# A change to a kernel

A Trainium2 kernel in raw Bass. Each change is traced through the code before it is run; then its result is given, and at the end why.

## The inputs

From the reference program:

~~~python
kernel_name = 'mk_adaln_d2_jaxref_r4_6d753e'
~~~

The reference program's inputs, by name, type and shape:

~~~text
L0_attn_X: float32 [2, 2048, 256]
L0_attn_W_q: float32 [256, 256]
L0_attn_W_k: float32 [256, 256]
L0_attn_W_v: float32 [256, 256]
L0_attn_W_o: float32 [256, 256]
L0_ffn_gate_w: float32 [8, 256]
L0_ffn_expert_w: float32 [8, 256, 256]
L0_c: float32 [2, 256]
L0_wmod: float32 [256, 1536]
L1_attn_key: float32 [512, 4, 256]
L1_attn_value: float32 [512, 4, 256]
L1_attn_u_w: float32 [512, 256]
L1_attn_u_b: float32 [512]
L1_attn_v_w: float32 [512, 256]
L1_attn_v_b: float32 [512]
L1_attn_o_w: float32 [256, 512]
L1_attn_o_b: float32 [256]
L1_attn_pos: float32 [8, 511]
L1_attn_zero: float32 [8, 1]
L1_attn_neg: float32 [8, 511]
L1_ffn_ln_w: float32 [256]
L1_ffn_Wg: float32 [256, 8]
L1_ffn_bg: float32 [8]
L1_ffn_W1a: float32 [8, 256, 1024]
L1_ffn_b1a: float32 [8, 1024]
L1_ffn_W1b: float32 [8, 256, 1024]
L1_ffn_b1b: float32 [8, 1024]
L1_ffn_W2: float32 [8, 1024, 256]
L1_ffn_b2: float32 [8, 256]
L1_c: float32 [2, 256]
L1_wmod: float32 [256, 1536]
~~~

## The kernel

This version passes the check below. Parts that the changes do not touch are left out, as marked.

~~~python
from contextlib import ExitStack
import numpy as np
import concourse.bass as bass
from concourse import mybir
F32 = mybir.dt.float32
BF16 = mybir.dt.bfloat16
I32 = mybir.dt.int32
U32 = mybir.dt.uint32
F32R = mybir.dt.float32r
ACT = mybir.ActivationFunctionType
ALU = mybir.AluOpType
AX = mybir.AxisListType
# ... lines 13 to 16 left out
CH = 512
TPC = CH // P
NCH = NTOK // CH
CPS = T // CH
NT = NTOK // P
H0, DH = 16, 16
HG = 4
NS = B * H0 // HG
JT = T // P
VW = 32
SPLIT = 3
Q_PARTS = (0, 0, 1, 1, 0, 2)
K_PARTS = (0, 1, 0, 1, 2, 0)
QROWS = DH * len(Q_PARTS)
# ... lines 31 to 55 left out
    def __init__(self, engine, sem, start=0):
        self.engine, self.sem, self.start, self.n = engine, sem, start, 0
# ... lines 58 to 65 left out
def first(i):
    return isinstance(i, int) and i == 0
def at(i, step, n):
    return slice(i * step, i * step + n) if isinstance(i, int) else bass.ds(i * step, n)
# ... lines 70 to 77 left out
    def sem(self, name):
        taken = self.nc.alloc_semaphore(name)
        Mem.of_stage.append(taken)
        return taken
# ... lines 82 to 166 left out
        for which in (GA, GB):
# ... lines 168 to 207 left out
def load_scores_rows(engine, k, s, qa, ka, loaded, groups=range(len(Q_PARTS))):
    for g in groups:
        qp, kp = Q_PARTS[g], K_PARTS[g]
        for dst, qk, part in ((qa, 0, qp), (ka, 1, kp)):
            src = k.qk_scr[qk, part][s * HG * DH:(s + 1) * HG * DH, :].rearrange("(h d) t -> d h t", h=HG)
# ... lines 213 to 215 left out
def projections(nc, a, k):
    with ExitStack() as stack:
# ... lines 218 to 225 left out
        parts = m.sb("parts", [P, 2, SPLIT, KT, CH], BF16)
# ... lines 227 to 232 left out
        h_ready, turned, hT_high, hT_ready = m.sem("a_h_ready"), m.sem("a_turned"), m.sem("a_hT_high"), m.sem("a_hT_ready")
# ... lines 234 to 239 left out
        NHG = H0 // HG
# ... lines 241 to 249 left out
        def last_chunk(i):
            return isinstance(i, int) and i == NCH - 1
        with nc.Block() as block:
            @block.sync
            def _(sp):
                def store(i):
# ... lines 256 to 258 left out
                    for hg in range(NHG):
                        sp.dma_start(
                            k.v_scr[at(b * NHG + hg, 1, 1), :, at(c, TPC, TPC), :].rearrange("s p u n -> (s p) u n"),
                            va[:, :, HG * hg:HG * hg + HG, :].rearrange("p u h n -> p u (h n)")).then_inc(va_stored, 16)
                    for qk in range(2):
                        sp.wait_ge(last_part, 2 * i + qk + 1)
                        for part in range(SPLIT):
# ... lines 266 to 273 left out
                for qk in range(2):
                    sp.wait_ge(parts_stored[qk], 16 * SPLIT * NCH)
                sp.wait_ge(va_stored, 16 * NHG * NCH)
            @block.gpsimd
            def _(pool):
                def add(i, qk):
                    pool.wait_ge(qk_taken, 4 * i + 2 * qk + 2)
                    if not first(i):
# ... lines 282 to 294 left out
                nc.gpsimd.memset(k.ka0[QROWS:QROWS + SPLIT, :, :], 1.0).then_inc(ones0_set, 1)
# ... lines 296 to 302 left out
            def _(dve):
                def norm(i):
                    c = Count(dve, own, AGGREGATE_STEPS + NORM_STEPS * i)
                    if not first(i):
                        dve.wait_ge(turned, i)
# ... lines 308 to 324 left out
                def chunk(i, par):
                    if not last_chunk(i):
                        norm(i + 1)
                    if first(i):
# ... lines 329 to 345 left out
            def _(act):
                def round_hT(i, par):
                    act.wait_ge(turned, i + 1)
                    nc.scalar.activation(hT[:, par, HI, :, :], p_t[:, :, :], ACT.Copy).then_inc(hT_high, 1)
                def take_v(i):
                    act.wait_ge(v_psum, i + 1)
                    if first(i):
# ... lines 353 to 357 left out
                def split(i, qk):
                    act.wait_ge(rot_ready, 2 * i + qk + 1)
                    if not first(i):
                        act.wait_ge(parts_stored[qk], 16 * SPLIT * i)
# ... lines 362 to 364 left out
                def load_first_stage(third):
                    if third == 0:
                        for qk in range(2):
                            act.wait_ge(parts_stored[qk], 16 * SPLIT * CPS)
# ... lines 369 to 372 left out
                def chunk(i, par):
# ... lines 374 to 376 left out
                    split(i, 0)
                    split(i, 1)
                    if isinstance(i, int) and CPS <= i < CPS + 3:
                        load_first_stage(i - CPS)
                act.wait_ge(w_loaded, 16)
                for cols in columns:
                    nc.scalar.activation(w[:, HI, :, cols], raw[:, :, cols], ACT.Copy).then_inc(w_high, 1)
                round_hT(0, 0)
                for i in range(NCH):
                    chunk(i, i % 2)
            @block.tensor
            def _(pe):
                def turn(i):
                    pe.wait_ge(h_ready, i + 1)
                    if not first(i):
                        pe.wait_ge(hT_ready, i)
                    for kt in range(KT):
                        for u in range(TPC):
                            last = nc.tensor.transpose(p_t[:, kt, u * P:(u + 1) * P], h[:, u, kt * P:(kt + 1) * P],
                                                       k.ident[:, :])
                    last.then_inc(turned, 1)
                def product(i, par, qk):
                    for s in range(2):
                        if not (first(i) and qk == 0):
                            pe.wait_ge(qk_taken, 4 * i + 2 * qk + s - 1)
                        for mb in range(KT):
                            for kt in range(KT):
                                col = (2 * qk + s) * D + mb * P
                                for wp, hp in PRODUCTS:
                                    last = nc.tensor.matmul(p_qk[:, s, mb, :], w[:, wp, kt, col:col + P], hT[:, par, hp, kt, :],
                                                            start=(kt, wp, hp) == (0, HI, HI),
                                                            stop=(kt, wp, hp) == (KT - 1, LO, HI))
                        last.then_inc(qk_psum, 1)
                def chunk(i, par):
                    pe.wait_ge(hT_ready, i + 1)
                    if first(i):
                        pe.wait_ge(w_ready, 3)
                    product(i, par, 0)
                    if not first(i):
                        pe.wait_ge(va_ready, i)
                    for u in range(TPC):
                        for kt in range(KT):
                            for wp, hp in PRODUCTS:
                                last = nc.tensor.matmul(p_v[:, u, :], hT[:, par, hp, kt, u * P:(u + 1) * P],
                                                        w[:, wp, kt, 4 * D:5 * D],
                                                        start=(kt, wp, hp) == (0, HI, HI),
                                                        stop=(kt, wp, hp) == (KT - 1, LO, HI))
                    last.then_inc(v_psum, 1)
                    if not last_chunk(i):
                        turn(i + 1)
                    product(i, par, 1)
                turn(0)
                all_chunks(pe, chunk)
UNITS = sum(TPC * (c + 1) for c in range(CPS))
NBUF = 3
def attention(nc, a, k):
    with ExitStack() as stack:
        m = Mem(nc, stack)
        NPROBS, NSCORES = 3, 3
        qa_rest = m.sb("qa", [P, NBUF - 1, HG, T], BF16)
        ka_rest = m.sb("ka", [P, NBUF - 1, HG, T], BF16)
        va_rest = m.sb("va3", [P, NBUF - 1, JT, HG * VW])
        qa = [k.qa0] + [qa_rest[:, n, :, :] for n in range(NBUF - 1)]
        ka = [k.ka0] + [ka_rest[:, n, :, :] for n in range(NBUF - 1)]
        va = [k.va0] + [va_rest[:, n, :, :] for n in range(NBUF - 1)]
        probs = m.sb("probs", [P, NPROBS, HG, CH])
        tile_max = m.sb("tile_max", [P, HG, TPC, CPS])
        row_max = m.sb("row_max", [P, HG, TPC])
        max_rest = m.sb("max_rest", [P, HG, TPC])
        max_parts = m.sb("max_parts", [P, TPC, SPLIT, HG], BF16)
        max_rows = m.sb("max_rows", [SPLIT * HG, 2, CH], BF16)
        o_sb = m.sb("o_sb", [P, CH])
        recip = m.sb("recip", [P, TPC, HG])
        p_s = m.ps("p_s", [P, NSCORES, CH])
        p_m = m.ps("p_m", [P, 2, 2, CH])
        p_o = m.ps("p_o", [P, CH])
        stage_loaded = k.stage_loaded
        scores_ready, probs_ready, probs_used = m.sem("scores_ready"), m.sem("probs_ready"), m.sem("probs_used")
# ... lines 455 to 461 stand in the diff
        sign, mag = (qa[IDLE][:, n, 0:2 * B * D].bitcast(F32).rearrange("p (b d) -> p b d", b=B) for n in range(2))
        gates_own = m.sem("b_gates_own")
# ... lines 464 to 469 stand in the diff
        assert len(max_units) == NMAX == 2 * len(units)
        diag_no = {}
        for n, (c, j) in enumerate(units):
            if j >= TPC * c:
                diag_no[n] = len(diag_no)
        DIAGS = len(diag_no)
        MAX_LEAD = 22
        MAXIMA = [(2, 1), (1, 0), (1, 0), (1, 0), (2, 1), (1, 2), (2, 1), (1, 0), (2, 0), (2, 0),
                  (2, 0), (1, 1), (1, 0), (2, 0), (2, 1), (1, 0), (2, 1), (1, 1), (1, 1), (2, 0),
                  (2, 1), (1, 0), (1, 0), (1, 1), (2, 1), (1, 1), (1, 1), (1, 0), (1, 0), (2, 1),
                  (1, 0), (2, 1), (1, 2), (2, 1), (1, 0), (2, 1), (1, 1), (1, 1), (1, 1), (1, 0)]
        assert sum(map(sum, MAXIMA)) == NMAX
        TURN_MAXIMA = {5: (2, False), 19: (3, False), 23: (0, True), 31: (1, True)}
        AFTER_O, AFTER_TURN_O = 0, 3
        assert UNITS - MAX_LEAD == 18 and AFTER_TURN_O == TPC - 1
        assert (NS - 2) % NBUF == 0
        def ends_chunk(u):
            c, i, bank, hp = max_units[u]
            return (i, bank, hp) == (TPC - 1, c, HG // 2 - 1)
        def all_stages(engine, stage):
            stage(0, 0, True, 1)
            with engine.Fori(0, (NS - 2) // NBUF) as turn:
                for n in range(1, NBUF + 1):
                    stage(NBUF * turn + n, n % NBUF, True, turn + (n + 1) // NBUF + ((n + 1) % NBUF > 0))
            stage(NS - 1, (NS - 1) % NBUF, False, 0)
        def maxima_of(n, pair, more):
            u0 = 2 * MAX_LEAD + sum(map(sum, MAXIMA[:n])) + (MAXIMA[n][0] if pair else 0)
            return [u for u in range(u0, u0 + MAXIMA[n][pair]) if u < NMAX or more]
        def maxima_turned_at(s, n, more):
            c, following = TURN_MAXIMA.get(n, (None, False))
            if c is None or following and not more:
                return None
            return (s + 1 if following else s), c
        def output_at(s, n):
            c, j = units[n]
            if j != AFTER_TURN_O or not c and first(s):
                return None
            return (s, c - 1) if c else (s - 1, CPS - 1)
        M_ORDER, S_ORDER = [], []
        for n, (c, j) in enumerate(units):
            M_ORDER += [("max", u) for pair in range(2) for u in maxima_of(n, pair, True)]
            S_ORDER += [("exp", HG * n + h) for h in range(HG)]
            if n in TURN_MAXIMA:
                S_ORDER.append(("rows", CPS * TURN_MAXIMA[n][1] + TURN_MAXIMA[n][0]))
            if j == AFTER_TURN_O:
                M_ORDER.append(("out", c - 1))
        M_AT, S_AT = {x: i for i, x in enumerate(M_ORDER)}, {x: i for i, x in enumerate(S_ORDER)}
        assert len(M_ORDER) % 2 == 0
        def m_bank(x):
            return M_AT[x] % 2
        def s_bank(x, buf):
            return (M_SHIFT * buf + S_AT[x]) % NSCORES
        M_SHIFT = len(S_ORDER) % NSCORES
        def wait_m_bank(pe, s, x, more):
            i = M_AT[x] - 2
            if i < 0:
                what, which = M_ORDER[i]
                which -= NMAX if what == "max" else CPS
                if first(s):
                    what, which = "max", 2 * MAX_LEAD + i
            else:
                what, which = M_ORDER[i]
            if first(s) and (what, which) == ("out", -1):
                what, which = M_ORDER[i - 2]
            if not more and what == "max" and which >= NMAX:
                while what == "max" and which >= NMAX:
                    i -= 2
                    what, which = M_ORDER[i]
            if what == "max":
                pe.wait_ge(max_taken, NMAX * s + which + 1)
            else:
                pe.wait_ge(att_ready, CPS * s + which + 2)
        def wait_s_bank(pe, s, x, more):
            i = S_AT[x] - NSCORES
            if i < 0 and first(s):
                if i + NSCORES < 2:
                    pe.wait_ge(max_rows_ready, i + NSCORES + 1)
                return
            if not more and S_ORDER[i][0] == "rows" and S_ORDER[i][1] >= CPS:
                i -= NSCORES
            what, which = S_ORDER[i]
            if what == "rows":
                pe.wait_ge(max_rows_ready, CPS * (s if i >= 0 else s - 1) + which + 1)
            else:
                pe.wait_ge(probs_ready, HG * UNITS * s + which + 1 - (0 if i >= 0 else HG * UNITS))
        with nc.Block(no_gpsimd_drain=True) as block:
            @block.gpsimd
            def _(pool):
                def load(s):
                    if s >= NBUF:
                        pool.wait_ge(probs_used, UNITS * (s - NBUF + 1))
                    load_scores_rows(pool, k, s, qa[s % NBUF], ka[s % NBUF], stage_loaded[s % NBUF])
                    load_values(pool, k, s, va[s % NBUF][:, :, :], stage_loaded[s % NBUF])
                def mask(s, n):
                    c, j = units[n]
                    lo = (j - TPC * c) * P
                    for h in range(HG):
                        pool.wait_ge(probs_ready, HG * (UNITS * s + n) + h + 1)
                        block_ = probs[:, (UNITS * s + n) % NPROBS, h, lo:lo + P]
                        last = nc.gpsimd.affine_select(block_, block_, pattern=[[1, P]], compare_op=ALU.is_ge, fill=0.0, base=0,
                                                       channel_multiplier=-1)
                    last.then_inc(diag_masked, 1)
                for s in range(1, NBUF):
                    load(s)
                for s in range(NS):
                    for n in diag_no:
                        mask(s, n)
                        if diag_no[n] == 2 * TPC - 1:
                            if s == 0:
                                pool.wait_ge(diag_masked, 2 * TPC)
                                for n1 in range(1, NBUF):
                                    nc.gpsimd.memset(ka[n1][QROWS:QROWS + SPLIT, :, :], 1.0).then_inc(ones_set, 1)
                                pool.wait_ge(ones_set, NBUF - 1)
                            elif s + NBUF - 1 < NS:
                                load(s + NBUF - 1)
            @block.sync
            def _(sp):
# ... lines 587 to 598 stand in the diff
                        if turned:
                            place(turned[0], (buf + TURN_MAXIMA[n][1]) % NBUF, turned[1])
                clear_last_stage(sp)
                for c in range(2):
                    place(0, 0, c)
                all_stages(sp, stage)
            @block.tensor
            def _(pe):
                def maximum(s, buf, u, at_bank):
                    c, i, bank, hp = max_units[u]
                    width = CH if bank < c else P * (i + 1)
                    for hh in range(2):
                        hd = 2 * hp + hh
                        q0 = (c * TPC + i) * P
                        last = nc.tensor.matmul(p_m[:, at_bank, hh, 0:width], qa[buf][0:QROWS, hd, q0:q0 + P],
                                                ka[buf][0:QROWS, hd, bank * CH:bank * CH + width],
                                                start=True, stop=bank < c)
                        if bank == c:
                            last = nc.tensor.matmul(p_m[:, at_bank, hh, width - P:width], k.identb[:, :],
                                                    k.masks[:, :], start=False, stop=True)
                    last.then_inc(max_scores, 1)
                def scores(s, buf, n, h, more):
                    c, j = units[n]
                    lo = max(0, j - TPC * c) * P
                    x = ("exp", HG * n + h)
                    wait_s_bank(pe, s, x, more)
                    nc.tensor.matmul(p_s[:, s_bank(x, buf), lo:CH], ka[buf][0:QROWS + SPLIT, h, j * P:(j + 1) * P],
                                     qa[buf][0:QROWS + SPLIT, h, c * CH + lo:(c + 1) * CH],
                                     start=True, stop=True).then_inc(scores_ready, 1)
                def values(s, buf, n):
                    c, j = units[n]
                    lo = max(0, j - TPC * c) * P
                    if n in diag_no:
                        pe.wait_ge(diag_masked, DIAGS * s + diag_no[n] + 1)
                    else:
                        pe.wait_ge(probs_ready, HG * (UNITS * s + n) + HG)
                    if j == 0 and (c or not first(s)):
                        pe.wait_ge(o_taken, CPS * s + c)
                    for h in range(HG):
                        last = nc.tensor.matmul(p_o[VW * h:VW * (h + 1), lo:CH], va[buf][:, j, VW * h:VW * (h + 1)],
                                                probs[:, (buf * UNITS + n) % NPROBS, h, lo:CH], start=j == 0, stop=j == TPC * (c + 1) - 1)
                    last.then_inc(probs_used, 1)
                def turn_maxima(n, at_bank):
                    pe.wait_ge(max_parts_ready, n + 1)
                    rows = p_s[:, at_bank, :].bitcast(BF16)
                    for i in range(TPC):
                        last = nc.tensor.transpose(rows[0:SPLIT * HG, i * P:(i + 1) * P],
                                                   max_parts[:, i, :, :].rearrange("p s h -> p (s h)"), k.identb[:, :])
                    last.then_inc(max_turned, 1)
                def turn_outputs(s, c, at_bank):
                    pe.wait_ge(o_taken, CPS * s + c + 1)
                    for u in range(TPC):
                        last = nc.tensor.transpose(p_m[:, at_bank, 0, u * P:(u + 1) * P], o_sb[:, u * P:(u + 1) * P],
                                                   k.ident[:, :])
                    last.then_inc(o_turned, 1)
                def stage(s, buf, more, loads):
# ... lines 655 to 661 stand in the diff
                            scores(s, buf, n, 2 * pair, more)
                            scores(s, buf, n, 2 * pair + 1, more)
                            if pair:
                                if n:
                                    values(s, buf, n - 1)
                                elif not first(s):
                                    values(s - 1, (buf - 1) % NBUF, UNITS - 1)
                            for u in maxima_of(n, pair, more):
                                if u == NMAX:
                                    pe.wait_ge(stage_loaded[nbuf], 16 * LOADS * loads)
                                wait_m_bank(pe, s, ("max", u), more)
                                if u < NMAX:
                                    maximum(s, buf, u, m_bank(("max", u)))
                                else:
                                    maximum(s + 1, nbuf, u - NMAX, m_bank(("max", u)))
                        turned = maxima_turned_at(s, n, more)
                        if turned:
                            x = ("rows", CPS * TURN_MAXIMA[n][1] + TURN_MAXIMA[n][0])
                            wait_s_bank(pe, s, x, more)
                            turn_maxima(CPS * turned[0] + turned[1], s_bank(x, buf))
                        out = output_at(s, n)
                        if out:
                            x = ("out", c - 1)
                            wait_m_bank(pe, s, x, more)
                            turn_outputs(*out, m_bank(x))
                pe.wait_ge(k.stage0_loaded, 16 * LOADS)
                for u in range(2 * MAX_LEAD):
                    if u >= 2:
                        pe.wait_ge(max_taken, u - 1)
                    maximum(0, 0, u, u % 2)
                    if ends_chunk(u):
                        turn_maxima(max_units[u][0], max_units[u][0])
                all_stages(pe, stage)
                values(NS - 1, (NS - 1) % NBUF, UNITS - 1)
                pe.wait_ge(att_ready, CPS * NS)
                pe.wait_ge(max_taken, NMAX * NS)
                turn_outputs(NS - 1, CPS - 1, 0)
            @block.scalar
            def _(act):
                def exponentials(s, buf, n):
                    c, j = units[n]
                    lo = max(0, j - TPC * c) * P
                    if n >= NPROBS or not first(s):
                        act.wait_ge(probs_used, UNITS * s + n - NPROBS + 1)
                    for h in range(HG):
                        act.wait_ge(scores_ready, HG * (UNITS * s + n) + h + 1)
                        nc.scalar.activation(probs[:, (buf * UNITS + n) % NPROBS, h, lo:CH],
                                             p_s[:, s_bank(("exp", HG * n + h), buf), lo:CH], ACT.Exp,
                                             scale=DH ** -0.5).then_inc(probs_ready, 1)
# ... lines 711 to 720 stand in the diff
                    for n, (c, j) in enumerate(units):
                        exponentials(s, buf, n)
                        if j == AFTER_O and c:
                            take_o(s, c - 1, n - 1)
                        elif j == AFTER_O and not first(s):
                            take_o(s - 1, CPS - 1, UNITS - 1)
# ... lines 727 to 735 stand in the diff
            def _(dve):
                def take_max(s, u, at_bank):
                    c, i, bank, hp = max_units[u]
                    width = CH if bank < c else P * (i + 1)
                    dve.wait_ge(max_scores, NMAX * s + u + 1)
                    nc.vector.tensor_reduce(out=tile_max[:, 2 * hp:2 * hp + 2, i, bank], in_=p_m[:, at_bank, :, 0:width],
                                            op=ALU.max, axis=AX.X).then_inc(max_taken, 1)
                def split_max(s, c):
                    n = CPS * s + c
                    step = Count(dve, own, MAX_OWN * n)
                    dve.wait_ge(max_taken, NMAX * s + sum(ends_chunk(u) * (u + 1) for u in range(NMAX) if max_units[u][0] == c))
                    if not first(n):
                        dve.wait_ge(max_turned, n)
                    part = [max_parts[:, :, q, :].rearrange("p i h -> p h i") for q in range(SPLIT)]
                    step.step(nc.vector.tensor_reduce(out=row_max[:, :, :], in_=tile_max[:, :, :, 0:c + 1],
                                                      op=ALU.max, axis=AX.X))
                    step.step(nc.vector.tensor_scalar(part[0], row_max[:, :, :], -1.0, None, ALU.mult))
                    step.step(nc.vector.scalar_tensor_tensor(out=max_rest[:, :, :], in0=row_max[:, :, :], scalar=-1.0,
                                                             in1=part[0], op0=ALU.mult, op1=ALU.subtract))
                    step.step(nc.vector.tensor_copy(part[1], max_rest[:, :, :]))
                    nc.vector.tensor_tensor(part[2], max_rest[:, :, :], part[1], ALU.subtract).then_inc(max_parts_ready, 1)
                    assert step.n == MAX_OWN
                def divide(s, c, at_bank):
                    n = CPS * s + c
                    b = s // (H0 // HG)
                    dve.wait_ge(o_turned, n + 1)
                    o = p_m[:, at_bank, 0, :].rearrange("p (u h w) -> p u h w", u=TPC, h=HG)
                    nc.vector.reciprocal(recip[:, :, :], o[:, :, :, DH]).then_inc(recip_ready, 1)
                    dve.wait_ge(recip_ready, n + 1)
                    nc.vector.tensor_tensor(
                        k.x[:, at(b * JT + c * TPC, 1, TPC), at(s % (H0 // HG), HG * DH, HG * DH)]
                        .rearrange("p u (h d) -> p u h d", h=HG),
                        o[:, :, :, 0:DH], recip[:, :, :].unsqueeze(3).to_broadcast([P, TPC, HG, DH]),
                        ALU.mult).then_inc(att_ready, 1)
                def stage(s, buf, more, loads):
                    for n, (c, j) in enumerate(units):
                        for pair in range(2):
                            for u in maxima_of(n, pair, more):
                                of, v = (s, u) if u < NMAX else (s + 1, u - NMAX)
                                take_max(of, v, m_bank(("max", u)))
                                if ends_chunk(v):
                                    split_max(of, max_units[v][0])
                        out = output_at(s, n)
                        if out:
                            divide(*out, m_bank(("out", c - 1)))
                nc.vector.memset(recip[:, :, :], 0.0).then_inc(att_ready, 1)
                for u in range(2 * MAX_LEAD):
                    take_max(0, u, u % 2)
                    if ends_chunk(u):
                        split_max(0, max_units[u][0])
                all_stages(dve, stage)
                dve.wait_ge(probs_used, UNITS * (NS - 2) + 1)
                guard_gates(nc, k, Count(dve, gates_own), sign, mag)
                divide(NS - 1, CPS - 1, 0)
class ExpertWeights:
    def __init__(self, nc, m):
        self.raw, self.raw_gate = m.sb("c_raw", [P, KT, E0 * D]), m.sb("c_raw_gate", [P, KT, E0])
        self.w = m.sb("w_expert", [P, 2, KT, E0 * D], F32R)
        self.gate = m.sb("w_gate0", [P, 2, KT, E0], F32R)
        self.iota = m.sb("iota_e", [P, E0])
    def bank(self, x, bank):
        return x[:, :, bank * CH:(bank + 1) * CH]
BANKS = E0 * D // CH
def output_projection(nc, a, k, ew):
    with ExitStack() as stack:
        m = Mem(nc, stack)
        w = m.sb("wo", [P, KT, D])
        xin = m.sb("o_xin", [P, 2, TPC, D])
        still = m.sb("o_still", [P, 2, TPC, D])
        aT = m.sb("o_aT", [P, 2, KT, CH])
        gated = m.sb("o_gated", [P, TPC, D])
        p_t = m.ps("o_pt", [P, 2, KT, CH])
        p_o = m.ps("o_po", [P, 2, TPC, D])
        w_loaded, still_ready = m.sem("o_w_loaded"), m.sem("o_still_ready")
        x_loaded = [m.sem(f"o_x_loaded{n}") for n in range(2)]
        turned, aT_ready, product = m.sem("o_turned_"), m.sem("o_aT_ready"), m.sem("o_product")
        scaled, x1_ready = m.sem("o_scaled"), m.sem("o_x1_ready")
# ... lines 813 to 816 left out
        with nc.Block() as block:
# ... lines 818 to 844 left out
            def _(act):
                def keep(i):
                    if i >= 2:
                        act.wait_ge(turned, i - 1)
                    nc.scalar.activation(still[:, i % 2, :, :], k.x[:, rows_of(i), :], ACT.Copy).then_inc(still_ready, 1)
                def copy(i):
                    act.wait_ge(turned, i + 1)
# ... lines 852 to 868 left out
            def _(pe):
                def turn(i):
# ... lines 871 to 877 left out
                    last.then_inc(turned, 1)
# ... lines 879 to 902 left out
def top1_experts(nc, a, k, ew):
    EPB = E0 // BANKS
    HALF = E0 // 2
    with ExitStack() as stack:
# ... lines 907 to 918 left out
        turned, hT_high, hT_ready, gate_psum = m.sem("c_turned"), m.sem("c_hT_high"), m.sem("c_hT_ready"), m.sem("c_gate_psum")
# ... lines 920 to 932 left out
        with nc.Block() as block:
# ... lines 934 to 937 left out
            def _(pool):
# ... lines 939 to 943 left out
                def tile(t, par, more):
                    if more == 2:
                        scale(t + 2, par)
                    if not first(t):
# ... lines 948 to 952 left out
                    if not first(t):
# ... lines 954 to 961 left out
            def _(act):
                def round_hT(t, par):
                    act.wait_ge(turned, t + 1)
                    nc.scalar.activation(hT[:, par, HI, :, :], p_t[:, :, :], ACT.Copy).then_inc(hT_high, 1)
                def tile(t, par, more):
                    if more:
                        round_hT(t + 1, 1 - par)
                    if not first(t):
# ... lines 970 to 978 left out
            def _(pe):
                def turn(t, par):
                    pe.wait_ge(h_ready, t + 1)
                    if not first(t):
# ... lines 983 to 985 left out
                    last.then_inc(turned, 1)
# ... lines 987 to 992 left out
                def choose(t, par):
                    pe.wait_ge(hT_ready, t + 1)
                    if not first(t):
                        pe.wait_ge(onehot_ready, t)
                    product(p_g[:, :], t, par, lambda part, kt: gate[:, part, kt, :], gate_psum)
                def experts(t, par, bank):
                    if first(t):
# ... lines 1000 to 1016 left out
            def _(dve):
# ... lines 1018 to 1046 left out
                def tile(t, par, more):
# ... lines 1048 to 1059 left out
                    if not first(t):
# ... lines 1061 to 1071 left out
def layer1(nc, a, k):
    with ExitStack() as stack:
# ... lines 1074 to 1131 left out
        turned, copied = m.sem("l_turned"), m.sem("l_copied")
# ... lines 1133 to 1166 left out
        with nc.Block(no_gpsimd_drain=True) as block:
# ... lines 1168 to 1249 left out
            def _(act):
# ... lines 1251 to 1257 left out
                def scale_h(j):
                    act.wait_ge(inv_ready, j + 1)
                    if j >= 2:
                        act.wait_ge(turned, turn_no[1, j - 2] + 1)
# ... lines 1262 to 1276 left out
                def copy(which, j):
                    act.wait_ge(turned, turn_no[which, j] + 1)
# ... lines 1279 to 1342 left out
            def _(pe):
                def turn(which, j):
# ... lines 1345 to 1354 left out
                    last.then_inc(turned, 1)
# ... lines 1356 to 1685 left out
def routed_experts(nc, a, k):
    with ExitStack() as stack:
# ... lines 1688 to 1707 left out
        turned, xT_high, xT_ready = m.sem("f_turned"), m.sem("f_xT_high"), m.sem("f_xT_ready")
# ... lines 1709 to 1731 left out
        with nc.Block(no_gpsimd_drain=True) as block:
            @block.sync
            def _(sp):
                def load(t):
                    size, par = SIZES[t], t % 2
                    if t:
                        sp.wait_ge(turned, t)
# ... lines 1739 to 1764 left out
            def _(pe):
                def turn(t):
# ... lines 1767 to 1773 left out
                    last.then_inc(turned, 1)
# ... lines 1775 to 1814 left out
            def _(act):
                def round_x(t):
                    act.wait_ge(turned, t + 1)
# ... lines 1818 to 1924 left out
                        pool.indirect_dma_start(out=k.y_rows[:, :],
                                                out_offset=bass.IndirectOffsetOnAxis(ap=y_to[:, t % 3, u:u + 1], axis=0),
                                                in_=y[:, u, :], in_offset=None).then_inc(y_stored, 16)
                for t in range(NTILES):
                    for q, (which, n) in enumerate(pieces):
                        if which == 1:
                            pool.wait_ge(w_high, PIECES * t + q + 1)
                            nc.gpsimd.tensor_tensor(piece_part(q, LO), piece_raw(q, t % 2), piece_part(q, HI),
                                                    ALU.subtract).then_inc(w1_ready, 1)
                    if t:
                        scatter(t - 1)
                scatter(NTILES - 1)
                pool.wait_ge(y_stored, 16 * blocks_to[NTILES])
def combine(nc, a, k, out):
    with ExitStack() as stack:
        m = Mem(nc, stack)
        ys = m.sb("g_ys", [P, 2, NT, D])
        res = m.sb("g_res", [P, NT, D])
        loaded, stored = [m.sem(f"g_loaded{i}") for i in range(NCH)], m.sem("g_stored")
        weighed, summed, gated, done = (m.sem("g_" + n) for n in ("weighed", "summed", "gated", "done"))
        def rows_of(i):
            return slice(i * TPC, (i + 1) * TPC)
        with nc.Block() as block:
            @block.sync
            def _(sp):
                for i in range(NCH):
                    for q in range(2):
                        row = q * SECOND + 1 + i * CH
                        sp.dma_start(ys[:, q, rows_of(i), :], k.y_rows[row:row + CH, :].rearrange("(u p) d -> p u d", p=P)
                                     ).then_inc(loaded[i], 16)
                clear_last_stage(sp)
                for i in range(NCH):
                    sp.wait_ge(done, i + 1)
                    sp.dma_start(out[i * CH:(i + 1) * CH, :].rearrange("(u p) d -> p u d", p=P), res[:, rows_of(i), :]
                                 ).then_inc(stored, 16)
                sp.wait_ge(stored, 16 * NCH)
            @block.scalar
            def _(act):
                for i in range(NCH):
                    act.wait_ge(loaded[i], 16 * 2)
                    for t in range(i * TPC, (i + 1) * TPC):
                        nc.scalar.activation(res[:, t, :], ys[:, 0, t, :], ACT.Copy, scale=k.weights[:, 0, t:t + 1]
                                             ).then_inc(weighed, 1)
            @block.vector
            def _(dve):
                for i in range(NCH):
                    rows = res[:, rows_of(i), :]
                    for t in range(i * TPC, (i + 1) * TPC):
                        dve.wait_ge(weighed, t + 1)
                        nc.vector.scalar_tensor_tensor(out=res[:, t, :], in0=ys[:, 1, t, :], scalar=k.weights[:, 1, t:t + 1],
                                                       in1=res[:, t, :], op0=ALU.mult, op1=ALU.add).then_inc(summed, 1)
                    dve.wait_ge(summed, (i + 1) * TPC)
                    nc.vector.tensor_tensor(rows, rows, k.mod(1, i // CPS, GB), ALU.mult).then_inc(gated, 1)
                    dve.wait_ge(gated, i + 1)
                    nc.vector.tensor_tensor(rows, rows, k.x[:, rows_of(i), :], ALU.add).then_inc(done, 1)
class Kept:
    def __init__(self, nc, m):
        self.ident = m.sb("ident", [P, P])
        self.identb = m.sb("identb", [P, P], BF16)
        self.masks = m.sb("masks", [P, P], BF16)
        self.mods = [None, m.sb("mods1", [P, B, 6, D])]
        self.stats = m.sb("stats", [P, NT, 6])
        self.mean, self.ve, self.rstd = m.sb("mean", [P, NT]), m.sb("ve", [P, NT]), m.sb("rstd", [P, NT])
        self.spread, self.neghalf = m.sb("spread", [P, NT]), m.sb("neghalf", [P, NT])
        self.x = m.sb("x", [P, NT, D])
        self.constants_loaded, self.stage0_loaded = m.sem("constants_loaded"), m.sem("stage0_loaded")
        self.y_stored, self.scattered = m.sem("y_stored"), m.sem("x_scattered")
        self.stage_loaded = [m.sem(f"stage_loaded{n}") for n in range(NBUF)]
        self.x_loaded = [m.sem(f"x_loaded{b}") for b in range(B)]
        self.power_set, self.ve_ready, self.rstd_ready = m.sem("power_set"), m.sem("ve_ready"), m.sem("rstd_ready")
        self.scaled, self.x2_ready = m.sem("c_scaled"), m.sem("c_x2_ready")
        self.weights = m.sb("weights", [P, 2, NT])
        self.slots = m.sb("slots", [P, 2, NT], U32)
        self.owners, self.rows = m.sb("owners", [P, NTILES], I32), m.sb("rows", [P, NTILES], I32)
        self.tails = m.sb("tails", [P, E1], I32)
        self.owner_ids = m.sb("owner_ids", [P, NTILES])
        def dram(name, shape, dt=F32):
            return nc.dram_tensor(name, shape, dt, kind="Internal").ap()
# ... lines 2003 to 2009 stand in the diff
        return self.mods[layer][:, at(b, 1, 1), which, :].to_broadcast([P, TPC, D])
    def mod1(self, layer, b, which):
        return self.mods[layer][:, at(b, 1, 1), which, :].rearrange("p o d -> p (o d)")
def end_stage(nc):
    for sem in Mem.cleared:
        nc.release_semaphore(sem)
    Mem.of_stage, Mem.cleared = [], Mem.of_stage
def clear_last_stage(sp):
    for sem in Mem.cleared:
        sp.sem_clear(sem)
def program(nc, a, out):
    Mem.cleared = []
    with ExitStack() as stack:
        m = Mem(nc, stack)
        k = Kept(nc, m)
        Mem.of_stage = []
        with ExitStack() as block0:
            k.mods[0] = Mem(nc, block0).sb("mods0", [P, B, 6, D])
            modulation(nc, a, k)
            end_stage(nc)
            with ExitStack() as first_stage:
                f = Mem(nc, first_stage)
                k.qa0, k.ka0 = f.sb("qa0", [P, HG, T], BF16), f.sb("ka0", [P, HG, T], BF16)
                k.va0 = f.sb("va0", [P, JT, HG * VW])
                projections(nc, a, k)
                end_stage(nc)
                attention(nc, a, k)
                end_stage(nc)
            with ExitStack() as both:
                ew = ExpertWeights(nc, Mem(nc, both))
                output_projection(nc, a, k, ew)
                end_stage(nc)
                top1_experts(nc, a, k, ew)
                end_stage(nc)
        layer1(nc, a, k)
        end_stage(nc)
        routed_experts(nc, a, k)
        end_stage(nc)
        combine(nc, a, k, out)
def lay_out(inputs):
    g = {n: np.asarray(v) for n, v in inputs.items()}
    swap = np.arange(D) ^ 1
    a = {"x": g["L0_attn_X"].reshape(NTOK, D)}
    for n in range(2):
        a[f"cT{n}"] = g[f"L{n}_c"].T.reshape(KT, P, B).transpose(1, 0, 2)
        a[f"wmod{n}"] = g[f"L{n}_wmod"]
    wq, wk, wv = (g[f"L0_attn_W_{c}"] for c in "qkv")
    a["wqkv"] = np.concatenate([wq.T, wq[swap].T, wk.T, wk[swap].T, wv.T], axis=1)
    a["woT"] = g["L0_attn_W_o"].T
    a["expertT"] = g["L0_ffn_expert_w"].transpose(2, 0, 1).reshape(D, E0 * D)
    a["gateT"] = g["L0_ffn_gate_w"].T
    a["iota8"] = np.tile(np.arange(E0, dtype=np.float32) - E0, (P, 1))
    a["w_uv"] = np.concatenate([g["L1_attn_u_w"].T, g["L1_attn_v_w"].T], axis=1)
    a["b_uv"] = np.concatenate([g["L1_attn_u_b"], g["L1_attn_v_b"]]).reshape(2 * FB1, P).T
    a["o_wT"] = g["L1_attn_o_w"].T
    a["o_b"] = g["L1_attn_o_b"]
    heads = np.stack([g["L1_attn_zero"][:, 0], g["L1_attn_pos"][:, 0], g["L1_attn_neg"][:, 0]])
    a["toep"] = np.repeat(heads, F1 // heads.shape[1], axis=1).reshape(3, FB1, P).transpose(2, 0, 1)
    a["ln_w"], a["Wg"], a["bg"] = g["L1_ffn_ln_w"], g["L1_ffn_Wg"], g["L1_ffn_bg"]
    a["W1a"], a["W1b"], a["W2"], a["b2"] = g["L1_ffn_W1a"], g["L1_ffn_W1b"], g["L1_ffn_W2"], g["L1_ffn_b2"]
    b1 = np.concatenate([g["L1_ffn_b1a"], g["L1_ffn_b1b"]], axis=1)
    a["b1"] = b1.reshape(E1, 2 * FB, P).transpose(0, 2, 1)
    a["before"] = np.triu(np.ones((P, P), np.float32), 1)
    a["ones"] = np.ones((P, P), np.float32)
    lin, whole, lone = [], 0, 0
    for size in SIZES:
        lin.append(2 * whole if size == ST else 2 * WHOLE + lone)
        whole, lone = whole + (size == ST), lone + (size == HT)
    experts = np.arange(E1)
    table = np.concatenate([lin, np.multiply(lin, HT), experts * REGION, experts, experts])
    token_no = np.arange(P)[:, None] + np.arange(NT) * P + 1
    a["tile_table"] = np.concatenate([np.tile(table, (P, 1)), token_no], axis=1).astype(np.float32)
    theta = np.power(np.float32(10000.0), np.float32(-2.0) * np.arange(DH // 2, dtype=np.float32) / np.float32(DH))
    angle = (np.arange(T, dtype=np.float32)[:, None] * theta[None, :]).T.repeat(2, axis=0)
    sign = np.where(np.arange(DH) % 2 == 0, -1, 1).astype(np.float32)[:, None]
    a["trig"] = np.stack([np.tile(np.cos(angle), (P // DH, 1)), np.tile(sign * np.sin(angle), (P // DH, 1))], axis=1)
    a["ident"] = np.eye(P, dtype=np.float32)
# ... lines 2087 to 2099 left out
~~~

## The check

Each version is built for the chip and then run in the instruction-level simulator with its race detector on. The run must end, and the outputs must be finite and agree with the reference within bounds. A version can fail by a data race, a semaphore race, a deadlock, NaN or inf, wrong values, a read of memory that it has not written, or a refusal by the build. The simulator fills memory that was never written with NaN and refuses most reads of bytes that still belong to an earlier tile.

## Change 1, to the kernel above

~~~diff
--- before.py
+++ after.py
@@ -455,7 +455,7 @@
         diag_masked = m.sem("diag_masked")
         max_scores, max_taken = m.sem("max_scores"), m.sem("max_taken")
         max_parts_ready, max_turned, max_rows_ready = m.sem("max_parts_ready"), m.sem("max_turned"), m.sem("max_rows_ready")
-        max_stored, max_placed = m.sem("max_stored"), m.sem("max_placed")
+        max_placed = [m.sem(f"max_placed{n}") for n in range(2)]
         o_taken, o_turned, att_ready = m.sem("o_taken"), m.sem("o_turned"), m.sem("att_ready")
         ones_set, own, recip_ready = m.sem("ones_set"), m.sem("b_own"), m.sem("recip_ready")
         IDLE = (NS - 1 + 1) % NBUF
@@ -464,6 +464,7 @@
         LOADS = 2 * len(Q_PARTS) + 1
         NMAX = 2 * UNITS
         MAX_OWN = 4
+        PLACED = 16 * SPLIT
         units = [(c, j) for c in range(CPS) for j in range(TPC * (c + 1))]
         max_units = [(c, i, bank, hp) for c in range(CPS) for i in range(TPC) for bank in range(c + 1)
                      for hp in range(HG // 2)]
@@ -587,12 +588,9 @@
                 def place(s, buf, c):
                     n = CPS * s + c
                     sp.wait_ge(max_rows_ready, n + 1)
-                    sp.dma_start(k.max_scr[c % 2], max_rows[:, c % 2, :]).then_inc(max_stored, 16)
-                    sp.wait_ge(max_stored, 16 * n + 16)
-                    if not first(n):
-                        sp.wait_ge(max_placed, 16 * n)
-                    sp.dma_start(qa[buf][QROWS:QROWS + SPLIT, :, c * CH:(c + 1) * CH],
-                                 k.max_scr[c % 2].rearrange("(o h) t -> o h t", o=SPLIT)).then_inc(max_placed, 16)
+                    for o in range(SPLIT):
+                        sp.dma_start(qa[buf][QROWS + o:QROWS + o + 1, :, c * CH:(c + 1) * CH],
+                                     max_rows[o * HG:(o + 1) * HG, c % 2, :]).then_inc(max_placed[c % 2], 16)
                 def stage(s, buf, more, loads):
                     for n in range(UNITS):
                         turned = maxima_turned_at(s, n, more)
@@ -655,7 +653,7 @@
                     nbuf = (buf + 1) % NBUF
                     for n, (c, j) in enumerate(units):
                         if j == 0:
-                            pe.wait_ge(max_placed, 16 * (CPS * s + c + 1))
+                            pe.wait_ge(max_placed[c % 2], PLACED * (CPS // 2 * s + c // 2 + 1))
                             if c == 0 and not first(s):
                                 pe.wait_ge(ones_set, NBUF - 1)
                         for pair in range(2):
@@ -711,10 +709,10 @@
                 def take_o(s, c, n_last):
                     act.wait_ge(probs_used, UNITS * s + n_last + 1)
                     nc.scalar.activation(o_sb[:, :], p_o[:, :], ACT.Copy).then_inc(o_taken, 1)
-                def take_rows(n, c, at_bank):
-                    act.wait_ge(max_turned, n + 1)
-                    if not (isinstance(n, int) and n < 2):
-                        act.wait_ge(max_stored, 16 * (n - 1))
+                def take_rows(s, c, at_bank):
+                    act.wait_ge(max_turned, CPS * s + c + 1)
+                    if not first(s) or c >= 2:
+                        act.wait_ge(max_placed[c % 2], PLACED * (CPS // 2 * s + c // 2))
                     nc.scalar.activation(max_rows[:, c % 2, :], p_s[:, at_bank, :].bitcast(BF16)[0:SPLIT * HG, 0:CH],
                                          ACT.Copy).then_inc(max_rows_ready, 1)
                 def stage(s, buf, more, loads):
@@ -727,9 +725,9 @@
                         turned = maxima_turned_at(s, n, more)
                         if turned:
                             at_bank = s_bank(("rows", CPS * TURN_MAXIMA[n][1] + TURN_MAXIMA[n][0]), buf)
-                            take_rows(CPS * turned[0] + turned[1], turned[1], at_bank)
+                            take_rows(*turned, at_bank)
                 for c in range(2):
-                    take_rows(c, c, c)
+                    take_rows(0, c, c)
                 all_stages(act, stage)
                 take_o(NS - 1, CPS - 1, UNITS - 1)
             @block.vector
@@ -2003,7 +2001,6 @@
         self.qk_rows = dram("qk_scr", [2 * SPLIT * B * D, T], BF16)
         self.v_scr = dram("v_scr", [NS, P, JT, HG * VW])
         self.x_slots, self.y_rows = dram("x_slots", [NSLOT, SW]), dram("y_rows", [YROWS, D])
-        self.max_scr = dram("max_scr", [2, SPLIT * HG, CH], BF16)
         self.qk_scr = {(qk, part): self.qk_rows[(qk * SPLIT + part) * B * D:(qk * SPLIT + part + 1) * B * D, :]
                        for qk in range(2) for part in range(SPLIT)}
     def mod(self, layer, b, which):
~~~

### Trace

1. The hunks, in order.
 - Semaphores: `max_stored` and the single `max_placed` become a two-element list `max_placed[0..1]`. The count stays at two.
 - New constant `PLACED = 16 * SPLIT` = 48.
 - `place`: the store to `k.max_scr`, its two waits and the load into `qa` become three SBUF-to-SBUF DMAs. They go from `max_rows` to `qa[buf]` rows 96, 97 and 98.
 - PE `stage`: the wait at `j == 0` moves to `max_placed[c % 2]`.
 - `take_rows(s, c, at_bank)`: new signature, with its reuse wait on `max_placed[c % 2]`. Both callers are changed.
 - The DRAM tensor `max_scr` is removed.

2. Sizes. `UNITS - MAX_LEAD == 18` gives UNITS = 40, and `AFTER_TURN_O == TPC - 1` gives TPC = 4. The sum 4·(1+2+3+4) = 40 gives CPS = 4. CH = 512, T = 2048, P = 128, QROWS = 16·6 = 96, SPLIT = 3 and HG = 4. CPS is even, so `CPS // 2` = 2 loses nothing. Chunk units start at n = 0, 4, 12 and 24. Turns fall after n = 5 (chunk 2), 19 (chunk 3), 23 (next stage, chunk 0) and 31 (next stage, chunk 1).

3. Does the new copy move the same bytes? `turn_maxima` packs `"p s h -> p (s h)"`, so row o·4+h of `max_rows` holds part o of head h. The old path viewed the scratch as `"(o h) t -> o h t"` and wrote `qa[96+o, h, c*512+t]`. The new source is `max_rows[o*HG:(o+1)*HG, c % 2, :]`, partitions 4o..4o+3 with 512 elements each. Its destination is partition 96+o, heads 0..3, 512 columns each. In order, source (h, t) meets destination (h, t). For o = 2 the source is partitions 8..11 and the destination is partition 98. The mapping is identical.

4. Are the operands legal? Both ends are SBUF and bf16, so there is no cast on the sync queue. The source takes its partitions from dim 0. The destination has one partition in dim 0, and its head dim steps T elements inside that partition, inside the [HG, T] row. This respects the Trainium skill's SBUF rule that partitions come from dim 0 alone. The destination shape is [1, 4, 512] and the source is [4, 512]. Both hold 2048 elements and differ only by a leading unit dim. Whether the builder compares ranks is not decided by any printed line, and the Trainium skill does not say. It remains a small build risk.

5. Completion counts. By the Trainium skill's DMA page, a DMA posts a total of 16 whatever number of engines it uses, and only the full amount means landed. Here the slowest dims are 4 and 4, so few engines share the data and the rest of the 16 arrives early. All three DMAs of one placement add 48, and every waiter asks for multiples of 48. A partial count from three DMAs cannot reach 48 before all have landed, provided no later placement adds to the same semaphore.

6. Can a later placement add early? Semaphore 0 carries (0,0), (0,2), (1,0), (1,2) and so on. `place(0, 0, 2)` first waits `max_rows_ready` ≥ 3. That increment comes from `take_rows(0, 2)`, which waits `max_placed[0]` ≥ 48·(0+1) = 48. So (0,0) has landed before (0,2) is issued. For (1,0) the ACT wait is 48·2 = 96, after (0,0) and (0,2). For (1,3) on semaphore 1 it is 48·(2+1) = 144, after (0,1), (0,3) and (1,1). For the last, (7,3), it is 48·15 = 720, and the total becomes 768. Placements on one semaphore never overlap.

7. Can PE's wait be passed by the wrong increment?
 - PE at (s, c) waits 48·(2s + c//2 + 1). At (0,0) that is 48. (0,2) cannot begin until PE turns chunk 2 after unit 5, later in PE's own program.
 - At (0,1), unit 4, it is 48 on semaphore 1. (0,3) is turned after unit 19.
 - At (3,2), unit 12, it is 48·8 = 384. The next placement on semaphore 0 is (4,0), turned after unit 23.
 - At (3,3), unit 24, it is 384 on semaphore 1. (4,1) is turned after unit 31.
 - At (7,3) it is 768, the final total. Each wait precedes the next increments on its semaphore.

8. `max_rows` reuse. Half c % 2 is rewritten by ACT only after the placement two before it has landed, by the numbers in step 6. The guard `not first(s) or c >= 2` skips exactly (0,0) and (0,1). The read side has `sp.wait_ge(max_rows_ready, n + 1)` before the DMAs. Both halves are covered.

9. The removed `max_placed >= 16*n` wait serialised placements. May (s,0) and (s,1) now be in flight together? They read different halves of `max_rows`, write different 512-column ranges of `qa`, and post to different semaphores. PE's exp matmuls for chunk c read only columns c·512 to (c+1)·512 of `qa`, so waiting on one semaphore covers them. The `maximum` matmuls read rows 0:96 only.

10. Is overwriting a `qa` buffer still ordered? (s+1, 0) goes to the buffer of stage s-2. The chain is: PE issues and completes the scores of s-2 in program order, turns maxima at unit 23 of s (`max_turned`), then ACT (`max_rows_ready`), then SP. The old write to the same bytes, (s-2, 0), was waited on by PE before those reads. Pool's loads of that buffer fill rows below 96. `sign` and `mag` lie in `qa[2]`, last placed for stage 5. DVE reaches them after stage 6's first `probs_used`, behind PE's waits for those placements.

11. Is there a cycle? SP waits on ACT, ACT on a placement two earlier and on PE's turn, and PE on placements turned earlier. Chunk 0 and chunk 1 placements come from the preamble or the preceding stage, and chunk 2 needs (s,0) and, through PE's turn after unit 5, (s,1). Dependencies always point back. Order on SP matches: (s,2), (s,3), (s+1,0), (s+1,1). ACT's `take_rows` uses the same list.

12. Names and ends. `take_rows(*turned, at_bank)` unpacks (stage, chunk). The threshold forms are still affine in the loop value. `m.sem` registers both new semaphores for clearing. PE waits on (7,2) and (7,3), which closes the last transfers. No printed line still names `max_stored` or `max_scr`.

13. Weighing. No ordering or value fault appears. The riskiest new access is the direct read of `max_rows` against ACT's rewrite. It is closed by `act.wait_ge(max_placed[c % 2], PLACED * (CPS // 2 * s + c // 2))`. The remaining doubt is the unit dim in the DMA shapes, at the build. The forecast is a pass.

Verdict before the run: it passes the check (chance of passing: 88 in 100).

### Result

The version passed the check. It also gave the right result on a Trainium2 chip.

## Why change 1 passed

A near version failed with a semaphore race:

~~~text
SemaphoreRace: PE (I-2966) waits for semaphore $151 max_placed >= 48, which can be met by SP (I-2650) (incremented it to 16), SP (I-2651) (incremented it to 32), SP (I-2652) (incremented it to 48) and also by SP (I-2654) (incremented it to 64), SP (I-2655) (incremented it to 80), SP (I-2656) (incremented it to 96): on hardware the wait may pass after either.
~~~

From that version to this one:

~~~diff
--- before.py
+++ after.py
@@ -456,5 +456,5 @@
         max_scores, max_taken = m.sem("max_scores"), m.sem("max_taken")
         max_parts_ready, max_turned, max_rows_ready = m.sem("max_parts_ready"), m.sem("max_turned"), m.sem("max_rows_ready")
-        max_placed = m.sem("max_placed")
+        max_placed = [m.sem(f"max_placed{n}") for n in range(2)]
         o_taken, o_turned, att_ready = m.sem("o_taken"), m.sem("o_turned"), m.sem("att_ready")
         ones_set, own, recip_ready = m.sem("ones_set"), m.sem("b_own"), m.sem("recip_ready")
@@ -591,5 +591,5 @@
                     for o in range(SPLIT):
                         sp.dma_start(qa[buf][QROWS + o:QROWS + o + 1, :, c * CH:(c + 1) * CH],
-                                     max_rows[o * HG:(o + 1) * HG, c % 2, :]).then_inc(max_placed, 16)
+                                     max_rows[o * HG:(o + 1) * HG, c % 2, :]).then_inc(max_placed[c % 2], 16)
                 def stage(s, buf, more, loads):
                     for n in range(UNITS):
@@ -654,5 +654,5 @@
                     for n, (c, j) in enumerate(units):
                         if j == 0:
-                            pe.wait_ge(max_placed, PLACED * (CPS * s + c + 1))
+                            pe.wait_ge(max_placed[c % 2], PLACED * (CPS // 2 * s + c // 2 + 1))
                             if c == 0 and not first(s):
                                 pe.wait_ge(ones_set, NBUF - 1)
@@ -710,8 +710,8 @@
                     act.wait_ge(probs_used, UNITS * s + n_last + 1)
                     nc.scalar.activation(o_sb[:, :], p_o[:, :], ACT.Copy).then_inc(o_taken, 1)
-                def take_rows(n, c, at_bank):
-                    act.wait_ge(max_turned, n + 1)
-                    if not (isinstance(n, int) and n < 2):
-                        act.wait_ge(max_placed, PLACED * (n - 1))
+                def take_rows(s, c, at_bank):
+                    act.wait_ge(max_turned, CPS * s + c + 1)
+                    if not first(s) or c >= 2:
+                        act.wait_ge(max_placed[c % 2], PLACED * (CPS // 2 * s + c // 2))
                     nc.scalar.activation(max_rows[:, c % 2, :], p_s[:, at_bank, :].bitcast(BF16)[0:SPLIT * HG, 0:CH],
                                          ACT.Copy).then_inc(max_rows_ready, 1)
@@ -726,7 +726,7 @@
                         if turned:
                             at_bank = s_bank(("rows", CPS * TURN_MAXIMA[n][1] + TURN_MAXIMA[n][0]), buf)
-                            take_rows(CPS * turned[0] + turned[1], turned[1], at_bank)
+                            take_rows(*turned, at_bank)
                 for c in range(2):
-                    take_rows(c, c, c)
+                    take_rows(0, c, c)
                 all_stages(act, stage)
                 take_o(NS - 1, CPS - 1, UNITS - 1)
~~~

The easiest place to break it is the preamble. `place(0, 0, 0)` and `place(0, 0, 1)` can be in flight together: `take_rows(0, 0, 0)` and `take_rows(0, 1, 1)` have no `max_placed` wait, and SP no longer waits for a placement to land.

In the near version all six DMAs increment one `max_placed`. The message shows PE's wait for 48 met either by I-2650 to I-2652 or with I-2654 to I-2656. The counts run from 16 to 96, so these are the first six increments: the three DMAs of `place(0, 0, 0)` and the three of `place(0, 0, 1)`. The second three are ordered neither after PE's wait nor after the first three, so the wait may pass after either. The Trainium skill's page on DMA bandwidth and descriptors gives the hardware reason: DMAs in flight that share a semaphore mix their partial completions.

Here `.then_inc(max_placed[c % 2], 16)` puts the two chunks on separate semaphores. Within one parity, `act.wait_ge(max_placed[c % 2], PLACED * (CPS // 2 * s + c // 2))` makes ACT wait for all earlier placements before it produces the rows that SP needs for the next. For (0,2) that is 48, exactly placement (0,0). PE's wait at (0,0) is also 48, and (0,2) is turned only after unit 5, later in PE's program. The same ACT wait protects each half of `max_rows` from being rewritten during its copy.

The trace in hindsight. Steps 6 and 7 decided it: placements of one parity are chained through ACT, and PE's thresholds 48, 384 and 768 recount correctly. Step 9 found the chunk 0 and chunk 1 overlap that the near version's message exposes, and closed it by separate semaphores, columns and halves. The result settles step 4's doubt: the build accepts the [1, 4, 512] destination with the [4, 512] source. The last stage being 7 rests on B, whose value is not printed. In step 10, the claim that Pool's loads fill only rows below 96 rests partly on left-out lines of `load_scores_rows`. The chip run also gave the right result.

To carry over. When a DMA path loses the wait that serialised its transfers, check whether two groups can be in flight on one semaphore. If they alternate between two semaphores, check that each group's full count is waited for before the next group on that same semaphore can be issued.
